# A change to a kernel

A Trainium2 kernel in raw Bass for eight cores. Each change is traced through the code before it is run; then its result is given, and at the end why.

## The inputs

From the reference program:

~~~python
kernel_name = 'mk_seq_postln_d1_jaxref_1024_f4214c'
def setup_inputs(seed: int = 0):
    np.random.seed(seed)
    _w = jnp.asarray
    def _L0_attn_setup():
        import jax, jax.numpy as jnp
        import numpy as np
        INV_SQRT2 = 0.7071067811865476
        def _haar_wavedec(x, level):
            details = []
            a = x
            for _ in range(level):
                e, o = (a[:, :, 0::2, :], a[:, :, 1::2, :])
                details.append((e - o) * INV_SQRT2)
                a = (e + o) * INV_SQRT2
            return [a] + details[::-1]
        def _haar_idwt_step(a, d):
            e = (a + d) * INV_SQRT2
            o = (a - d) * INV_SQRT2
            B, H, Lh, Dh = a.shape
            return jnp.stack([e, o], axis=3).reshape(B, H, 2 * Lh, Dh)
        key = jax.random.key(seed)
        ks = jax.random.split(key, 6)
        B, L, D, H, M = (8, 4096, 1024, 16, 3)
        Dh = D // H
        return {'query': jax.random.normal(ks[0], (B, L, D), jnp.float32), 'W_qkv': jax.random.normal(ks[1], (3 * D, D), jnp.float32) * 0.02, 'b_qkv': jnp.zeros((3 * D,), jnp.float32), 'W_out': jax.random.normal(ks[2], (D, D), jnp.float32) * 0.02, 'b_out': jnp.zeros((D,), jnp.float32), 'weight_q': jax.random.normal(ks[3], (H, M, Dh), jnp.float32), 'weight_v': jax.random.normal(ks[4], (H, M, Dh), jnp.float32)}
    _L0_attn_in = _L0_attn_setup()
    def _L0_ffn_setup():
        import jax, jax.numpy as jnp
        import numpy as np
        DIM = 1024
        HIDDEN = 3072
        SCALE = 1.0 / 127.0
        def _dequant(w_int, dtype):
            return w_int.astype(dtype) * jnp.asarray(SCALE, dtype)
        key = jax.random.key(seed)
        k_x, k_g, k_u, k_d = jax.random.split(key, 4)
        x = jax.random.normal(k_x, (4, 2048, DIM), dtype=jnp.float32)
        w_gate = jax.random.randint(k_g, (HIDDEN, DIM), -127, 128, dtype=jnp.int32)
        w_up = jax.random.randint(k_u, (HIDDEN, DIM), -127, 128, dtype=jnp.int32)
        w_down = jax.random.randint(k_d, (DIM, HIDDEN), -127, 128, dtype=jnp.int32)
        return {'x': x, 'w_gate': w_gate, 'w_up': w_up, 'w_down': w_down}
    _L0_ffn_in = _L0_ffn_setup()
    _d = {
        "L0_attn_query": _L0_attn_in["query"],
        "L0_attn_W_qkv": _L0_attn_in["W_qkv"],
        "L0_attn_b_qkv": _L0_attn_in["b_qkv"],
        "L0_attn_W_out": _L0_attn_in["W_out"],
        "L0_attn_b_out": _L0_attn_in["b_out"],
        "L0_attn_weight_q": _L0_attn_in["weight_q"],
        "L0_attn_weight_v": _L0_attn_in["weight_v"],
        "L0_ffn_w_gate": _L0_ffn_in["w_gate"],
        "L0_ffn_w_up": _L0_ffn_in["w_up"],
        "L0_ffn_w_down": _L0_ffn_in["w_down"],
    }
    _x0 = _d["L0_attn_query"]
    _d["L0_attn_query"] = jax.random.normal(jax.random.fold_in(jax.random.key(seed), 1), (2, 8192, 1024), dtype=_x0.dtype)
    del _x0
    return _d
~~~

## The kernel

This version passes the check below. Parts that the changes do not touch are left out, as marked.

~~~python
import numpy as np
import concourse.bass as bass
import concourse.mybir as mybir
from concourse.bass_utils import run_bass_kernel_spmd
F32 = mybir.dt.float32
BF16 = mybir.dt.bfloat16
I32 = mybir.dt.int32
I8 = mybir.dt.int8
U8 = mybir.dt.uint8
AF = mybir.ActivationFunctionType
ALU = mybir.AluOpType
NCORES = 8
D = 1024
TOK = 2048
NCH = 8
NG = 4
TG = 512
HCN = 24
NQ = 12
S_DEQ = 1.0 / 127.0
S_DEQ2 = S_DEQ * S_DEQ
EPS = 1e-5
NT = 16
NY = 3
NINV = 6
NB = 32
# ... lines 27 to 29 left out
BLOCKS = ([(0, 0), (1, 0), (0, 1), (1, 1)] + [(c, u) for c in range(2, NCH) for u in (0, 1)]
          + [(c, u) for c in range(NCH) for u in (2, 3)])
def _tiles(ap_):
    return ap_.rearrange("p (t i) -> p t i", i=128)
def _wout_bank(t, n):
    return (4 if t <= 6 else (4, 0, 2)[t % 3]) + n
GU_ORDER = ("M5g", "N2g", "M5u", "N2u", "M1g", "M3g", "Q4g", "M1u", "M7g", "N6g", "M3u", "Q4u", "M7u", "N6u")
GU_A = {"g": 6, "u": 2}
GU_B = {"g": 7, "u": 3}
GU_C = {"g": 4, "u": 0}
GU_D = {"g": 5, "u": 1}
NK = HCN // 2
XSLOT = (0, 1, 2, 3, 12, 13, 6, 7, 8, 14, 15, 9, 4, 10, 5, 11)
DN_BANKS = ((6, 7, 4, 5), (2, 3, 0, 1))
def _gu_done(j, name):
    return 14 * j + GU_ORDER.index(name) + 1
def _build_nc():
    nc = bass.Bass("TRN2", target_bir_lowering=False)
    xn_d = nc.dram_tensor("xn", [TOK, D], F32, kind="ExternalInput").ap()
    wq_d = nc.dram_tensor("wq", [NCH, 128, 8 * 128], F32, kind="ExternalInput").ap()
    wv_d = nc.dram_tensor("wv", [NCH, 128, 8 * 128], F32, kind="ExternalInput").ap()
    wo_d = nc.dram_tensor("wo", [NCH, 128, D], F32, kind="ExternalInput").ap()
    wgu_d = nc.dram_tensor("wgu", [NQ, 128, 8 * 512], I8, kind="ExternalInput").ap()
    wd_d = nc.dram_tensor("wd", [128, HCN * D], I8, kind="ExternalInput").ap()
    wfeat_d = nc.dram_tensor("wfeat", [128, NCH * 6], F32, kind="ExternalInput").ap()
    biasp_d = nc.dram_tensor("biasp", [128, NCH * 2], F32, kind="ExternalInput").ap()
    bout_d = nc.dram_tensor("bout", [1, D], F32, kind="ExternalInput").ap()
    y_d = nc.dram_tensor("y", [TOK, D], F32, kind="ExternalOutput").ap()
    AB = 212800
    _resv = nc.alloc_sbuf_tensor("resv", [128, AB], U8)
    BASE = nc.lookup_mloc(_resv).addr
    def at32(name, off, n):
        return nc.alloc_sbuf_tensor_at(name, [128, n], F32, offset=BASE + off).ap()
    def at16(name, off, n):
        return nc.alloc_sbuf_tensor_at(name, [128, n], BF16, offset=BASE + off).ap()
    cons = at32("t_cons", 0, 16)
    bias = at32("t_bias", 64, 16)
# ... lines 67 to 84 left out
    x1n = at16("t_x1n", o_x1n, NT * D)
# ... lines 86 to 98 left out
    a1 = at16("t_a1", o_t + 512, 512).rearrange("p (t i) -> p t i", i=64)
    qb = at16("t_q", o_t + 4096, 4 * TG)
    pr = at16("t_p", o_t + 8192, 2 * 1024)
    haar = at16("t_haar", o_t + 12288, 128)
# ... lines 103 to 105 left out
    def h_block(pair, r, k):
        o = 256 * (pair % 4) + 128 * r
        return h3[:, NK * k:NK * (k + 1), o:o + 128]
    def h_slot(pair, name):
        order = {"s1": 0, "s7": 1, "s6": 2, "free": 3}
        for _ in range(pair % 4):
            order = {"s7": order["free"], "s1": order["s1"], "s6": order["s7"], "free": order["s6"]}
        return hs[:, order[name]]
    def w_block(k, n):
        return wd3[:, NK * k:NK * (k + 1), TG * n:TG * (n + 1)]
    def xblk(kb, gi):
        return x1T[:, 4 * kb:4 * kb + 4, TG * gi:TG * (gi + 1)]
    def x_temp(hh, i):
        if hh == 0:
            return tx[i]
        return x1n[:, 2048 * i:2048 * (i + 1)].rearrange("p (k t) -> p k t", t=TG)
    def x_form(hh, m):
        if m in ("M1", "M3", "Q4"):
            return x_temp(hh, ("M1", "M3", "Q4").index(m))
        return {"M5": xblk(1, 1), "N2": xblk(0, 0), "M7": xblk(1, 0), "N6": xblk(0, 1)}[m]
    w_at = {"M5": 0, "M3": 1, "Q4": 2, "N6": 3, "M7": 4, "N2": 5, "M1": 6}
    pt = at32("t_pt", o_t, 6 * TG)
    def part(j, i):
        if j >= NQ:
            return pt[:, TG * i:TG * (i + 1)]
        o = D * (1, 2, 0)[i // 2] + TG * (i % 2)
        return yb[:, o:o + TG]
    def w_form(j, m, u):
        o = 1024 * w_at[m] + 512 * u
        return wslot[j % 2][:, o:o + 512]
    pb = [nc.alloc_psum_tensor(f"pb{i}", [128, 512], F32).ap() for i in range(8)]
    S = nc.alloc_semaphore
# ... lines 138 to 158 left out
    s_table = S("act_table")
    s_half = S("half_const")
    s_x1 = S("x1n")
    s_x1D = S("x1T")
    s_xt = S("x_sum")
    s_wgu = [S(f"wgu{i}") for i in range(2)]
    s_wf = S("w_sum")
    s_gu = S("gate_up")
    s_p5 = S("m5_copy")
    s_cp = S("corner_copy")
    s_w = S("w_pre")
    s_z = S("z_copy")
    s_fin = S("gate_up_final")
    s_silu = S("silu")
    s_h = S("hidden")
    s_wd = S("wdload")
    s_wp = S("wd_in_place")
    s_tf = S("wd_sum")
    s_hp = S("h_sum")
    s_dn = S("down")
    s_p3 = S("m3_copy")
    s_dw = S("down_pre")
    s_pc = S("down_corner_copy")
    s_zd = S("down_z_copy")
    s_df = S("down_final")
    s_y2 = S("y2")
    s_yn = S("y_norm")
    s_yst = [S(f"ystore{i}") for i in range(NY)]
    def ybt(t):
        return yb[:, D * (t % NY):D * (t % NY + 1)]
    def xrt(t):
        return xr[:, D * XSLOT[t]:D * (XSLOT[t] + 1)]
    def xbft(t):
        return xbf[:, D * (t % 4):D * (t % 4 + 1)]
    def slabt(c, si):
        return slab[:, 1024 * (2 * c + si):1024 * (2 * c + si + 1)]
    def q_buf(b):
        return _tiles(qb[:, TG * (b % 4):TG * (b % 4 + 1)])
    def p_buf(c):
        return _tiles(pr[:, 1024 * (c % 2):1024 * (c % 2 + 1)])
    def sync_prog(e):
        def x_load(t):
            e.dma_start(out=xrt(t), in_=xn_d[128 * t:128 * (t + 1), :]).then_inc(s_x[t], 16)
        for t in range(4):
            x_load(t)
        e.dma_start(out=wfeat, in_=wfeat_d).then_inc(s_wfeat, 16)
        e.dma_start(out=bias, in_=biasp_d).then_inc(s_bias, 16)
        for t in range(4, 8):
            x_load(t)
# ... lines 208 to 212 left out
        for t in range(NT):
# ... lines 214 to 216 left out
            e.dma_start_transpose(out=x1T[:, :, 128 * (t % 8):128 * (t % 8 + 1)],
                                  in_=x1n[:, D * t:D * (t + 1)]).then_inc(s_x1D, 16)
        for t in range(NT):
            if t < NT - 1:
                e.wait_ge(s_yn, t + 1)
                e.dma_start(out=y_d[128 * t:128 * (t + 1), :], in_=ybt(NT + t)).then_inc(s_yst[(NT + t) % NY], 16)
            else:
                for n in range(2):
                    e.wait_ge(s_yn, t + 1 + n)
                    e.dma_start(out=y_d[128 * t:128 * (t + 1), TG * n:TG * (n + 1)],
                                in_=ybt(NT + t)[:, TG * n:TG * (n + 1)]).then_inc(s_yst[(NT + t) % NY], 16)
        for i in range(NY):
            n_st = len([t for t in range(NT) if (NT + t) % NY == i]) + (1 if (2 * NT - 1) % NY == i else 0)
            e.wait_ge(s_yst[i], 16 * n_st)
    def pool_prog(e):
        e.memset(cons[:, 0:1], EPS).then_inc(s_memset, 1)
        e.memset(cons[:, 2:3], -0.5).then_inc(s_half, 1)
        def slab_load(c):
            e.dma_start(out=slabt(c, 0), in_=wq_d[c]).then_inc(s_slab[2 * c], 16)
            e.dma_start(out=slabt(c, 1), in_=wv_d[c]).then_inc(s_slab[2 * c + 1], 16)
        def haar_diag(n, cols, pattern, off, sign):
            e.wait_ge(s_haar, n)
            e.affine_select(out=cols, in_=cols, pattern=pattern, compare_op=ALU.not_equal, fill=sign,
                            base=-off, channel_multiplier=1).then_inc(s_haar, 1)
        def wo_load(kk):
            e.dma_start(out=wo[:, D * kk:D * (kk + 1)], in_=wo_d[kk]).then_inc(s_wo[kk], 16)
        def bias_add(t):
            e.wait_ge(s_x[t], 16)
            e.wait_ge(s_cast, t + 1)
            e.dma_start(out=xrt(t), in_=bout_d.to_broadcast([128, D]),
                        accum_op=ALU.add).then_inc(s_xb[t], 16)
        def wgu_load(j):
            w = wslot[j % 2]
            if j < 2:
                e.wait_ge(s_proj, (48, 60)[j])
            elif j in (NQ, NQ + 1):
                e.wait_ge(s_dn, 7 * 3 + (4, 6)[j - NQ])
            else:
                e.wait_ge(s_gu, _gu_done(j - 2, "Q4u"))
            e.dma_start(out=w[:, 0:3072], in_=wgu_d[j % NQ][:, 0:3072]).then_inc(s_wgu[j % 2], 16)
            if j >= 2:
                e.wait_ge(s_gu, _gu_done(j - 2, "N6u"))
            e.dma_start(out=w[:, 3072:4096], in_=wgu_d[j % NQ][:, 3072:4096]).then_inc(s_wgu[j % 2], 16)
        def rstd_pool(L):
            e.wait_ge(s_ag, L + 1)
            e.tensor_scalar(out=rs[:, L % 2:L % 2 + 1], in0=mv[:, 2 * (L % 2) + 1:2 * (L % 2) + 2], scalar1=EPS,
                            scalar2=None, op0=ALU.add).then_inc(s_rs, 1)
            e.wait_ge(s_rs, 2 * L + 1)
            e.tensor_tensor(out=rs[:, L % 2:L % 2 + 1], in0=rs[:, L % 2:L % 2 + 1], in1=cons[:, 2:3],
                            op=ALU.pow).then_inc(s_rs, 1)
        slab_load(0)
        e.memset(haar, 0.0).then_inc(s_haar, 1)
        for k in range(2):
            haar_diag(1 + k, haar[:, 64:128], [[-1, 64]], 64 * k, 1.0 - 2.0 * k)
        for k in range(4):
            haar_diag(3 + k, haar[:, 32:64], [[-1, 32]], 32 * k, 1.0 - 2.0 * (k % 2))
        for k in range(4):
            haar_diag(7 + k, haar[:, 0:32].rearrange("p (s g) -> p s g", g=16), [[0, 2], [-1, 16]], 32 * k, 1.0)
        for k in range(4):
            haar_diag(11 + 2 * k, haar[:, 0:16], [[-1, 16]], 32 * k + 16, 1.0)
            haar_diag(12 + 2 * k, haar[:, 16:32], [[-1, 16]], 32 * k + 16, -1.0)
        for c in range(1, NCH):
            slab_load(c)
        for kk in range(NCH):
            wo_load(kk)
        for t in range(10):
            bias_add(t)
        wgu_load(0)
        for t in range(10, NT):
            bias_add(t)
        wgu_load(1)
        e.wait_ge(s_half, 1)
        rstd_pool(11)
        def wd_load(q):
            e.wait_ge(s_wout, 2 * NT)
            e.wait_ge(s_x1, 11)
            e.dma_start(out=wd[:, 6 * D * q:6 * D * (q + 1)],
                        in_=wd_d[:, 6 * D * q:6 * D * (q + 1)]).then_inc(s_wd, 16)
        for j in range(2, 2 * NQ):
            wgu_load(j)
            if j in (2, 3):
                wd_load(2 * (j - 2))
                wd_load(2 * (j - 2) + 1)
            elif j in (4, 6, 8, 10):
                rstd_pool(10 + j // 2)
            elif j == NQ + 1:
                rstd_pool(NT + 6)
                rstd_pool(NT + 7)
    def tensor_prog(e):
        def haar_mm(t):
            e.wait_ge(s_cast, t + 1)
            for i in range(2):
                k = 2 * t + i
                if k >= 4:
                    e.wait_ge(s_hev, k - 3)
                for kk in range(4):
                    f = 128 * (4 * i + kk)
                    mm = e.matmul(pb[4 + k % 4][:, 128 * kk:128 * (kk + 1)], xbft(t)[:, f:f + 128], haar,
                                  start=True, stop=True, skip_group_check=True)
                mm.then_inc(s_hm, 1)
        def proj(b):
            c, u = BLOCKS[b]
            e.wait_ge(s_hev, 8 * (u + 1))
            for si in range(2):
                e.wait_ge(s_slab[2 * c + si], 16)
                if b >= 2:
                    if si == 0:
                        e.wait_ge(s_q, 4 * (b - 1))
                    else:
                        e.wait_ge(s_pv, 2 * (b - 1))
                for kk in range(8):
                    mm = e.matmul(pb[2 * (b % 2) + si], slabt(c, si)[:, 128 * kk:128 * (kk + 1)],
                                  xh[:, u // 2, kk, TG * (u % 2):TG * (u % 2 + 1)],
                                  start=(kk == 0), stop=(kk == 7))
                mm.then_inc(s_proj, 1)
        def wout_mm(t, n, ks):
            for kk in ks:
                mm = e.matmul(pb[_wout_bank(t, n)], mix[:, kk * TOK + 128 * t:kk * TOK + 128 * (t + 1)],
                              wo[:, D * kk + TG * n:D * kk + TG * (n + 1)],
                              start=(kk == 0), stop=(kk == 7), skip_group_check=True)
            return mm
        def wout(t):
# ... lines 339 to 342 left out
            for n in range(2):
                if t == 0:
                    e.wait_ge(s_hev, 2 * NT)
                elif t <= 6:
                    e.wait_ge(s_y1, 2 * (t - 1) + n + 1)
                elif t <= 8:
                    e.wait_ge(s_q, 4 * (t + 24))
                    e.wait_ge(s_pv, 2 * (t + 24))
                else:
                    e.wait_ge(s_y1, 2 * (t - 3) + n + 1)
                if t == 8:
                    e.wait_ge(s_mix, NINV * 15)
                    wout_mm(t, n, range(7))
                else:
                    wout_mm(t, n, range(8)).then_inc(s_wout, 1)
            if t == 8:
# ... lines 359 to 381 left out
        def product(j, name):
            m, u = name[0:2], name[2]
            if m == "M5":
                bank, opens = GU_A[u], True
            elif m == "N2":
                bank, opens = GU_B[u], True
            elif m == "M3":
                bank, opens = GU_A[u], False
            elif m == "Q4":
                bank, opens = GU_B[u], False
            elif m == "N6":
                bank, opens = GU_D[u], False
# ... lines 394 to 400 left out
            mm.then_inc(s_gu, 1)
        def down_product(bank, left, right, opens):
            for c in range(NK):
                yield c
                mm = e.matmul(pb[bank], left[:, c], right[:, c], start=(opens and c == 0), stop=(c == NK - 1),
                              skip_group_check=True)
            mm.then_inc(s_dn, 1)
        def down_pair(pair):
            hh, first, second = pair // 4, pair % 4 == 0, pair % 4 == 1
# ... lines 410 to 418 left out
            else:
                e.wait_ge(s_y2, 4 * (pair - 2) + 1)
                e.wait_ge(s_pc, 2 * (pair - 2) + 1)
            for c in down_product(a, h_block(pair, 0, 0), w_block(0, 1), True):
                if first and c == NK - 1:
                    e.wait_ge(s_h, done - 1)
            if not first and not second:
                e.wait_ge(s_y2, 4 * (pair - 2) + 2)
                e.wait_ge(s_pc, 2 * (pair - 2) + 2)
            for c in down_product(b, h_block(pair, 1, 1), w_block(1, 0), True):
                pass
# ... lines 430 to 448 left out
        def quad(j):
            hh, q = j // NQ, j % NQ
            if q == 0:
                e.wait_ge(s_x1D, 128 * (hh + 1))
                if hh == 1:
                    e.wait_ge(s_y2, 12)
                    e.wait_ge(s_pc, 6)
            else:
                e.wait_ge(s_silu, 4 * j)
# ... lines 458 to 460 left out
            if q == 0:
                if hh == 0:
                    e.wait_ge(s_y1, 30)
                else:
                    e.wait_ge(s_y2, 13)
                    e.wait_ge(s_pc, 7)
            else:
                e.wait_ge(s_cp, 4 * j)
            product(j, "M5u")
            if q == 0 and hh == 1:
                e.wait_ge(s_y2, 14)
                e.wait_ge(s_pc, 8)
            product(j, "N2u")
            e.wait_ge(s_w, 2 * j + 1)
# ... lines 475 to 501 left out
    def scalar_prog(e):
        def haar_evict(t):
            for i in range(2):
                k = 2 * t + i
                e.wait_ge(s_hm, k + 1)
                e.activation(out=xh[:, t // 8, 4 * i:4 * i + 4, 128 * (t % 8):128 * (t % 8 + 1)],
                             in_=_tiles(pb[4 + k % 4]), func=AF.Copy, bias=0.0, scale=1.0).then_inc(s_hev, 1)
        def q_evict(b):
            c = BLOCKS[b][0]
# ... lines 511 to 515 left out
            e.activation(out=dst[:, :, 0:16], in_=src[:, :, 0:16], func=AF.Identity,
                         bias=bq8[:, c:c + 1], scale=al3[:, c, 0:1]).then_inc(s_q, 1)
            e.activation(out=dst[:, :, 16:32], in_=src[:, :, 16:32], func=AF.Copy,
                         bias=0.0, scale=al3[:, c, 1:2]).then_inc(s_q, 1)
            e.activation(out=dst[:, :, 32:64], in_=src[:, :, 32:64], func=AF.Copy,
                         bias=0.0, scale=al3[:, c, 2:3]).then_inc(s_q, 1)
            e.activation(out=dst[:, :, 64:128], in_=src[:, :, 64:128], func=AF.Copy,
                         bias=0.0, scale=C_L1).then_inc(s_q, 1)
        def rstd(L):
            e.wait_ge(s_ag, L + 1)
            e.activation(out=rs[:, L % 2:L % 2 + 1], in_=mv[:, 2 * (L % 2) + 1:2 * (L % 2) + 2], func=AF.Ln,
                         bias=cons[:, 0:1], scale=1.0).then_inc(s_rs, 1)
            e.wait_ge(s_rs, 2 * L + 1)
            e.activation(out=rs[:, L % 2:L % 2 + 1], in_=rs[:, L % 2:L % 2 + 1], func=AF.Exp,
                         bias=0.0, scale=-0.5).then_inc(s_rs, 1)
        for t in range(4):
            haar_evict(t)
# ... lines 533 to 549 left out
        for t in range(8, 11):
            rstd(t)
        e.activation(out=cons[:, 3:4], in_=cons[:, 0:1], func=AF.Silu, bias=0.0, scale=1.0).then_inc(s_table, 1)
        def m5_copy(j, i):
            e.wait_ge(s_gu, _gu_done(j, "M5" + "gu"[i]))
            if j == 0:
                e.wait_ge(s_wout, 2 * NT)
            elif j == NQ:
                e.wait_ge(s_dn, 7 * 4)
            else:
                e.wait_ge(s_w, 2 * j - 1 + i)
            e.activation(out=part(j, i), in_=pb[GU_A["gu"[i]]], func=AF.Copy, bias=0.0, scale=1.0).then_inc(s_p5, 1)
        def corner_copy(j, i):
            u = "gu"[i // 2]
            e.wait_ge(s_gu, _gu_done(j, ("M3", "Q4")[i % 2] + u))
            if j == 0:
                e.wait_ge(s_wout, 2 * NT)
            elif j == NQ:
                e.wait_ge(s_dn, 7 * 4)
            else:
                e.wait_ge(s_fin, 4 * j - 3 + (1, 0, 3, 2)[i])
                if i >= 2:
                    e.wait_ge(s_h, 4 * j - 5 + i)
            e.activation(out=part(j, 2 + i), in_=pb[(GU_A, GU_B)[i % 2][u]], func=AF.Copy,
                         bias=0.0, scale=1.0).then_inc(s_cp, 1)
        def z_copy(j, i):
            u = "gu"[i]
            e.wait_ge(s_gu, _gu_done(j, "M1" + u))
            if i == 1 and j > 0:
                e.wait_ge(s_h, 4 * j)
            if j == 0:
                e.wait_ge(s_y1, 32 - 4 * i)
            elif j == NQ:
                e.wait_ge(s_y2, 12 + 4 * i)
            e.activation(out=pb[GU_D[u]], in_=pb[GU_C[u]], func=AF.Copy, bias=0.0, scale=-1.0).then_inc(s_z, 1)
        def silu(j, i, bank):
            if j > 0:
                e.wait_ge(s_h, 4 * (j - 1) + i + 1)
            if j == NQ:
                e.wait_ge(s_dn, 7 * 4)
            e.activation(out=sg[i], in_=pb[bank], func=AF.Silu, bias=0.0, scale=S_DEQ).then_inc(s_silu, 1)
        def m3_copy(pair):
            t = 2 * pair
            e.wait_ge(s_dn, 7 * pair + 1)
            if pair % 4 == 0:
                e.wait_ge(s_w, 2 * NQ * (pair // 4 + 1))
            if t >= NY:
                e.wait_ge(s_yst[(NT + t) % NY], 16 * (t // NY))
            e.activation(out=ybt(NT + t)[:, 0:TG], in_=pb[DN_BANKS[pair % 2][0]], func=AF.Copy,
                         bias=0.0, scale=1.0).then_inc(s_p3, 1)
        def down_corner(pair, i):
            t = 2 * pair + i
            e.wait_ge(s_dn, 7 * pair + (3, 5)[i])
            if i == 0:
                e.wait_ge(s_dw, pair + 1)
            elif t >= NY:
                e.wait_ge(s_yst[(NT + t) % NY], 16 * (t // NY))
            e.activation(out=ybt(NT + t)[:, TG * i:TG * (i + 1)], in_=pb[DN_BANKS[pair % 2][i]], func=AF.Copy,
                         bias=0.0, scale=1.0).then_inc(s_pc, 1)
        def down_z(pair):
            cc, d = DN_BANKS[pair % 2][2:4]
            e.wait_ge(s_dn, 7 * pair + 4)
            if pair % 4 == 1:
                e.wait_ge(s_h, 4 * NQ * (pair // 4 + 1))
            elif pair % 4 >= 2:
                e.wait_ge(s_y2, 4 * (pair - 2) + 4)
            e.activation(out=pb[d], in_=pb[cc], func=AF.Copy, bias=0.0, scale=1.0).then_inc(s_zd, 1)
        for hh in range(2):
            for q in range(NQ):
                j = NQ * hh + q
                m5_copy(j, 0)
                m5_copy(j, 1)
                z_copy(j, 0)
                corner_copy(j, 0)
                silu(j, 0, GU_A["g"])
                corner_copy(j, 1)
                z_copy(j, 1)
                silu(j, 1, GU_B["g"])
                e.wait_ge(s_fin, 4 * j + 1)
                silu(j, 2, GU_C["g"])
                corner_copy(j, 2)
                e.wait_ge(s_fin, 4 * j + 2)
                silu(j, 3, GU_D["g"])
                corner_copy(j, 3)
            e.activation(out=cons[:, 4 + hh:5 + hh], in_=cons[:, 0:1], func=AF.Ln,
                         bias=cons[:, 0:1], scale=1.0).then_inc(s_table, 1)
            m3_copy(4 * hh)
            for pair in range(4 * hh, 4 * hh + 4):
# ... lines 638 to 646 left out
            if hh == 0:
                e.activation(out=cons[:, 6:7], in_=cons[:, 0:1], func=AF.Silu, bias=0.0, scale=1.0).then_inc(s_table, 1)
    def vector_prog(e):
        def cast(t):
            e.wait_ge(s_x[t], 16)
            if t >= 4:
                e.wait_ge(s_hm, 2 * (t - 3))
            e.tensor_copy(xbft(t), xrt(t)).then_inc(s_cast, 1)
        def alphas():
            e.wait_ge(s_wfeat, 16)
            for j, cst in ((0, C_L3), (1, C_L3), (2, C_L2)):
                e.scalar_tensor_tensor(out=al3[:, :, j], in0=wf3[:, :, j], scalar=cst,
                                       in1=wf3[:, :, 3 + j], op0=ALU.mult, op1=ALU.mult).then_inc(s_alpha, 1)
            e.wait_ge(s_bias, 16)
            e.tensor_scalar(out=bv8, in0=bias3[:, :, 1], scalar1=8.0, scalar2=None,
                            op0=ALU.mult).then_inc(s_alpha, 1)
            e.wait_ge(s_alpha, 4)
            e.scalar_tensor_tensor(out=bq8, in0=bias3[:, :, 0], scalar=8.0, in1=al3[:, :, 0],
                                   op0=ALU.mult, op1=ALU.mult).then_inc(s_alpha, 1)
        def qv_product(b):
# ... lines 667 to 671 left out
            dst = p_buf(c)[:, 4 * (u % 2):4 * (u % 2) + 4, :]
            vsrc = _tiles(pb[2 * (b % 2) + 1])
            qsrc = q_buf(b)
            e.scalar_tensor_tensor(out=dst[:, :, 0:16], in0=vsrc[:, :, 0:16], scalar=bv8[:, c:c + 1],
                                   in1=qsrc[:, :, 0:16], op0=ALU.add, op1=ALU.mult).then_inc(s_pv, 1)
            e.tensor_tensor(out=dst[:, :, 16:128], in0=vsrc[:, :, 16:128], in1=qsrc[:, :, 16:128],
                            op=ALU.mult).then_inc(s_pv, 1)
        def inverse(c, half):
# ... lines 680 to 682 left out
            e.tensor_tensor(out=a2[:, :, 0:16], in0=p[:, :, 0:16], in1=p[:, :, 16:32],
                            op=ALU.add).then_inc(s_mix, 1)
            e.tensor_tensor(out=a2[:, :, 16:32], in0=p[:, :, 0:16], in1=p[:, :, 16:32],
                            op=ALU.subtract).then_inc(s_mix, 1)
            e.wait_ge(s_mix, n + 2)
            e.tensor_tensor(out=a1[:, :, 0:32], in0=a2, in1=p[:, :, 32:64], op=ALU.add).then_inc(s_mix, 1)
            e.tensor_tensor(out=a1[:, :, 32:64], in0=a2, in1=p[:, :, 32:64], op=ALU.subtract).then_inc(s_mix, 1)
            m = _tiles(mix[:, c * TOK + 1024 * half:c * TOK + 1024 * (half + 1)])
            e.wait_ge(s_mix, n + 4)
            e.tensor_tensor(out=m[:, :, 0:64], in0=a1, in1=p[:, :, 64:128], op=ALU.add).then_inc(s_mix, 1)
            e.tensor_tensor(out=m[:, :, 64:128], in0=a1, in1=p[:, :, 64:128], op=ALU.subtract).then_inc(s_mix, 1)
        def yt(L):
            return xrt(L) if L < NT else ybt(L)
        def bn_half(L, n, done, count):
            st = bst[:, 12 * (L % 2):12 * (L % 2 + 1)]
            e.wait_ge(done, count)
            e.bn_stats(out=st[:, 6 * n:6 * (n + 1)], in_=yt(L)[:, TG * n:TG * (n + 1)]).then_inc(s_bn, 1)
        def bn_join(L):
            e.wait_ge(s_bn, 2 * L + (3 if L >= NT and L % 2 == 0 else 2))
            e.bn_aggr(out=mv[:, 2 * (L % 2):2 * (L % 2 + 1)], in_=bst[:, 12 * (L % 2):12 * (L % 2 + 1)]).then_inc(s_ag, 1)
        def stats(L, done):
            for n in range(2):
                bn_half(L, n, done, 2 * L + n + 1)
            bn_join(L)
        def normalise(L, dst, lo, hi, done):
            if lo == 0:
                e.wait_ge(s_rs, 2 * L + 2)
            e.tensor_scalar(out=dst, in0=yt(L)[:, lo:hi], scalar1=mv[:, 2 * (L % 2):2 * (L % 2) + 1],
                            scalar2=rs[:, L % 2:L % 2 + 1], op0=ALU.subtract, op1=ALU.mult).then_inc(done, 1)
        def x1_norm(t):
            normalise(t, x1n[:, D * t:D * (t + 1)], 0, D, s_x1)
        def y_norm(t):
            normalise(NT + t, ybt(NT + t), 0, D, s_yn)
        def w_sum(j, i):
            w = wslot[j % 2].rearrange("p (s f) -> p s f", f=1024)
            if i == 0:
                e.wait_ge(s_wgu[j % 2], 32 * (j // 2 + 1))
                if j in (NQ, NQ + 1):
                    e.wait_ge(s_dn, 7 * 3 + (4, 7)[j - NQ])
                if j >= 2:
                    e.wait_ge(s_gu, _gu_done(j - 2, "N6u"))
                e.tensor_tensor(out=w[:, 4:6], in0=w[:, 0:4:3], in1=w[:, 2:3].to_broadcast([128, 2, 1024]),
                                op=ALU.add).then_inc(s_wf, 1)
            elif i == 1:
                e.wait_ge(s_wf, 3 * j + 1)
                e.tensor_tensor(out=w[:, 0:4:3], in0=w[:, 0:4:3], in1=w[:, 1:2].to_broadcast([128, 2, 1024]),
                                op=ALU.add).then_inc(s_wf, 1)
            else:
                if j == NQ:
                    e.wait_ge(s_dn, 7 * 3 + 6)
                e.tensor_tensor(out=w[:, 6], in0=w[:, 1], in1=w[:, 2], op=ALU.subtract).then_inc(s_wf, 1)
        def wd_in_place(i):
            c = slice(4 * (i % 3), 4 * (i % 3) + 4)
            e.wait_ge(s_wd, 64)
            out, b = ((w_block(0, 1), w_block(1, 1)), (w_block(1, 0), w_block(0, 0)))[i // 3]
            e.tensor_tensor(out=out[:, c], in0=out[:, c], in1=b[:, c], op=ALU.subtract).then_inc(s_wp, 1)
        def wd_sum(hh, s, i):
            c = slice(4 * i, 4 * i + 4)
            if s == 0:
                e.wait_ge(s_wd, 64)
                e.wait_ge(s_gu, _gu_done(NQ * (hh + 1) - 2, "N6u"))
                a, b = w_block(0, 0), w_block(1, 1)
            else:
                e.wait_ge(s_gu, _gu_done(NQ * (hh + 1) - 1, "N6u"))
                e.wait_ge(s_h, 4 * NQ * (hh + 1))
                e.wait_ge(s_wp, 6)
                e.wait_ge(s_tf, 9 * hh + i + 1)
                a, b = (w_block(1, 0), w_block(0, 1))[s - 1], tf[:, 0]
            e.tensor_tensor(out=tf[:, s, c], in0=a[:, c], in1=b[:, c], op=ALU.add).then_inc(s_tf, 1)
        def h_sum(pair, i):
            hh = pair // 4
            n = 5 * pair
            if pair % 4 == 0:
                e.wait_ge(s_gu, _gu_done(NQ * (hh + 1) - 1, "N6u"))
                e.wait_ge(s_h, 4 * NQ * (hh + 1) - 1)
                if pair > 0:
                    e.wait_ge(s_dn, 7 * pair)
            else:
                e.wait_ge(s_h, 4 * NQ * (hh + 1))
                e.wait_ge(s_dn, 7 * (pair - 1) + (0, 0, 4, 6, 6)[i])
            if i in (1, 4):
                e.wait_ge(s_hp, n + i)
            blocks = {(r, k): h_block(pair, r, k) for r in range(2) for k in range(2)}
            out, a, b = ((h_slot(pair, "s7"), blocks[0, 1], blocks[1, 1]), (blocks[0, 1], blocks[0, 1], blocks[0, 0]),
                         (h_slot(pair, "s1"), blocks[0, 0], blocks[1, 1]),
                         (h_slot(pair, "s6"), blocks[1, 0], blocks[0, 0]),
                         (blocks[1, 0], blocks[1, 0], blocks[1, 1]))[i]
            e.tensor_tensor(out=out, in0=a, in1=b, op=ALU.subtract if i in (0, 3) else ALU.add).then_inc(s_hp, 1)
        def down_pre(pair):
            a, b, cc, d = DN_BANKS[pair % 2]
            e.wait_ge(s_dn, 7 * pair + 2)
            e.wait_ge(s_p3, pair + 1)
            if pair % 4 == 0:
                e.wait_ge(s_silu, 4 * NQ * (pair // 4 + 1))
            elif pair % 4 == 1:
                e.wait_ge(s_z, 2 * NQ * (pair // 4 + 1))
            else:
                e.wait_ge(s_zd, pair - 1)
            e.tensor_tensor(out=pb[cc], in0=pb[b], in1=ybt(NT + 2 * pair)[:, 0:TG], op=ALU.add).then_inc(s_dw, 1)
        def down_final(pair, i):
            bank = pb[DN_BANKS[pair % 2][2 + i]]
            e.wait_ge(s_dn, 7 * pair + 6 + i)
            e.wait_ge(s_pc, 2 * pair + 1 + i)
            e.tensor_tensor(out=bank, in0=bank, in1=ybt(NT + 2 * pair + i)[:, TG * i:TG * (i + 1)],
                            op=ALU.subtract).then_inc(s_df, 1)
        def down_out(pair, i):
            t, n = ((2 * pair, 1), (2 * pair + 1, 0), (2 * pair, 0), (2 * pair + 1, 1))[i]
            if i < 2:
                e.wait_ge(s_pc, 2 * pair + 1 + i)
                if t >= NY:
                    e.wait_ge(s_yst[(NT + t) % NY], 16 * (t // NY))
            else:
                e.wait_ge(s_df, 2 * pair + i - 1)
            e.scalar_tensor_tensor(out=ybt(NT + t)[:, TG * n:TG * (n + 1)], in0=pb[DN_BANKS[pair % 2][i]],
                                   scalar=S_DEQ2, in1=x1n[:, D * t + TG * n:D * t + TG * (n + 1)],
                                   op0=ALU.mult, op1=ALU.add).then_inc(s_y2, 1)
        def down_stats(pair, i):
            t, n = ((2 * pair, 1), (2 * pair + 1, 0), (2 * pair, 0), (2 * pair + 1, 1))[i]
            bn_half(NT + t, n, s_y2, 4 * pair + i + 1)
        def x_sum(hh, i):
            e.wait_ge(s_x1D, 128 * (hh + 1))
            if hh == 0 and i == 0:
                e.wait_ge(s_mix, NINV * 16)
            if hh == 1 and i < 3:
                e.wait_ge(s_y2, 12)
            if i >= 3:
                e.wait_ge(s_xt, 5 * hh + i)
            out, a, b = ((x_temp(hh, 0), xblk(0, 0), xblk(1, 1)), (x_temp(hh, 1), xblk(0, 1), xblk(1, 1)),
                         (x_temp(hh, 2), xblk(1, 0), xblk(0, 0)), (xblk(1, 0), xblk(1, 0), xblk(1, 1)),
                         (xblk(0, 1), xblk(0, 0), xblk(0, 1)))[i]
            e.tensor_tensor(out=out, in0=a, in1=b, op=ALU.subtract if i in (1, 2) else ALU.add).then_inc(s_xt, 1)
        def w_pre(j, i):
            u = "gu"[i]
            e.wait_ge(s_gu, _gu_done(j, "N2" + u))
            e.wait_ge(s_p5, 2 * j + 1 + i)
            if i == 0 and j > 0:
                e.wait_ge(s_silu, 4 * j)
            elif i == 1 and j > 0:
                e.wait_ge(s_h, 4 * j - 1)
            if j == 0:
                e.wait_ge(s_y1, 2 * NT)
            elif j == NQ:
                e.wait_ge(s_zd, 3 + i)
            e.tensor_tensor(out=pb[GU_C[u]], in0=pb[GU_B[u]], in1=part(j, i), op=ALU.subtract).then_inc(s_w, 1)
        def final(j, i):
            u = "gu"[i // 2]
            e.wait_ge(s_gu, _gu_done(j, ("M7", "N6")[i % 2] + u))
            e.wait_ge(s_cp, 4 * j + 2 * (i // 2) + 2)
            bank = pb[(GU_C, GU_D)[i % 2][u]]
            e.tensor_tensor(out=bank, in0=bank, in1=part(j, 2 + 2 * (i // 2) + 1 - i % 2),
                            op=ALU.subtract).then_inc(s_fin, 1)
        def h_mult(j, i):
            hc = j % NQ + (0, NQ, 0, NQ)[i]
            gi = (1, 0, 0, 1)[i]
            e.wait_ge(s_silu, 4 * j + i + 1)
            if i < 2:
                e.wait_ge(s_cp, 4 * j + 3 + i)
                up = part(j, 4 + i)
            else:
                e.wait_ge(s_fin, 4 * j + i + 1)
                up = pb[(GU_C, GU_D)[i - 2]["u"]]
            e.tensor_tensor(out=h[:, hc * 1024 + gi * TG:hc * 1024 + (gi + 1) * TG],
                            in0=up, in1=sg[i], op=ALU.mult).then_inc(s_h, 1)
        def y1_add(t):
            e.wait_ge(s_xb[t], 16)
            for n in range(2):
                e.wait_ge(s_wout, 2 * t + n + 1)
                e.tensor_tensor(out=xrt(t)[:, TG * n:TG * (n + 1)], in0=pb[_wout_bank(t, n)],
                                in1=xrt(t)[:, TG * n:TG * (n + 1)], op=ALU.add).then_inc(s_y1, 1)
        for t in range(4):
            cast(t)
# ... lines 854 to 880 left out
        for t in range(8, NT):
# ... lines 882 to 884 left out
            if t < 10:
                stats(t, s_y1)
            elif t == 10:
                x_sum(0, 0)
            elif t < 13:
                x_sum(0, 2 * t - 21)
                x_sum(0, 2 * t - 20)
            elif t == 13:
                stats(10, s_y1)
            elif t == 14:
                x1_norm(10)
                stats(11, s_y1)
        for hh in range(2):
            for q in range(NQ):
                j = NQ * hh + q
                if j == NQ:
# ... lines 901 to 903 left out
                    bn_join(NT + 7)
                else:
                    w_pre(j, 0)
                    if q > 0:
                        h_mult(j - 1, 3)
                    w_pre(j, 1)
                if q < NQ - 1:
                    for i in range(3):
                        w_sum(j + 1, i)
                else:
                    for i in range(3):
                        wd_sum(hh, 0, i)
                if j in (NQ, NQ + 1):
                    y_norm(6 + j - NQ)
                if 1 <= j < 10 and j % 2:
                    x1_norm(11 + j // 2)
                elif 1 <= j < 10:
                    stats(11 + j // 2, s_y1)
                if j in (3, 5, 7, 9):
                    wd_in_place((j - 3) // 2)
                elif j in (10, 11):
                    wd_in_place(j - 6)
                final(j, 0)
                final(j, 1)
                if q == 0 and hh == 1:
                    e.wait_ge(s_dn, 7 * 4)
                h_mult(j, 0)
                h_mult(j, 1)
                final(j, 2)
                if q < NQ - 1:
                    final(j, 3)
                    h_mult(j, 2)
            first = 4 * hh
            h_mult(j, 2)
            h_sum(first, 0)
            h_sum(first, 1)
            final(j, 3)
            h_mult(j, 3)
            h_sum(first, 2)
            down_pre(first)
            h_sum(first, 3)
            h_sum(first, 4)
            for i in range(3):
                wd_sum(hh, 1, i)
            down_out(first, 0)
            down_stats(first, 0)
            for i in range(3):
                wd_sum(hh, 2, i)
            down_out(first, 1)
            down_stats(first, 1)
            down_final(first, 0)
            down_out(first, 2)
            down_stats(first, 2)
            bn_join(NT + 2 * first)
            h_sum(first + 1, 0)
            h_sum(first + 1, 1)
            down_final(first, 1)
            down_out(first, 3)
            down_stats(first, 3)
            bn_join(NT + 2 * first + 1)
            h_sum(first + 1, 2)
            down_pre(first + 1)
            h_sum(first + 1, 3)
            h_sum(first + 1, 4)
            y_norm(2 * first)
            y_norm(2 * first + 1)
            for pair in range(first + 1, first + 4):
                more = pair < first + 3
                if pair > first + 1:
                    y_norm(2 * pair - 1)
                    down_pre(pair)
                if more:
                    h_sum(pair + 1, 0)
                    h_sum(pair + 1, 1)
                elif hh == 0:
                    x_sum(1, 0)
                    x_sum(1, 1)
                down_out(pair, 0)
                down_stats(pair, 0)
                if more:
                    h_sum(pair + 1, 2)
                elif hh == 0:
                    for i in range(2, 5):
                        x_sum(1, i)
                down_out(pair, 1)
                down_stats(pair, 1)
                if pair == 3:
                    for i in range(3):
                        w_sum(NQ, i)
                down_final(pair, 0)
                down_out(pair, 2)
                if pair == 3:
                    w_pre(NQ, 0)
                else:
                    down_stats(pair, 2)
                    bn_join(NT + 2 * pair)
                    if more:
                        h_sum(pair + 1, 3)
                    y_norm(2 * pair)
                down_final(pair, 1)
                down_out(pair, 3)
                if pair == 3:
                    w_pre(NQ, 1)
                else:
                    down_stats(pair, 3)
                    bn_join(NT + 2 * pair + 1)
                if more:
                    h_sum(pair + 1, 4)
            if hh == 1:
                t = NT - 1
                normalise(NT + t, ybt(NT + t)[:, 0:TG], 0, TG, s_yn)
                normalise(NT + t, ybt(NT + t)[:, TG:D], TG, D, s_yn)
    with nc.Block() as block:
        block.sync(sync_prog)
        block.scalar(scalar_prog)
        block.tensor(tensor_prog)
        block.vector(vector_prog)
        block.gpsimd(pool_prog)
    return nc
def _pack_lhsT(w_t, n_out_chunks):
    d_in, d_out = w_t.shape
    k = d_in // 128
    a = w_t.reshape(k, 128, n_out_chunks, 128)
    return np.ascontiguousarray(a.transpose(2, 1, 0, 3)).reshape(n_out_chunks, 128, k * 128)
# ... lines 1028 to 1040 left out
    def _to_i8(a):
        assert a.dtype == np.int32 and a.dtype.byteorder in ("=", "<")
        return np.ascontiguousarray(a.view(np.int8)[..., 0::4])
# ... lines 1044 to 1051 left out
    def _per_partition(a):
        return np.ascontiguousarray(a.reshape(NCH, 128, -1).transpose(1, 0, 2)).reshape(128, -1)
# ... lines 1054 to 1059 left out
def kernel(**inputs):
    x = np.asarray(inputs["L0_attn_query"], dtype=np.float32)
    common = _host_pack(inputs)
    _BREV = [0, 4, 2, 6, 1, 5, 3, 7]
    xt = x.reshape(16384 // 128, 16, 8, D)[:, :, _BREV, :].transpose(0, 2, 1, 3).reshape(16384, D)
    nc = _build_nc()
    in_maps = [dict(common, xn=np.ascontiguousarray(xt[i * TOK:(i + 1) * TOK])) for i in range(NCORES)]
    res = run_bass_kernel_spmd(nc, in_maps, core_ids=list(range(NCORES)))
    out = np.concatenate([np.asarray(res.results[i]["y"]) for i in range(NCORES)], axis=0)
    out = out.reshape(16384 // 128, 8, 16, D).transpose(0, 2, 1, 3)[:, :, _BREV, :]
    return np.ascontiguousarray(out.reshape(2, 8192, D).astype(np.float32))
~~~

## The check

Each version is built for the chip and then run in the instruction-level simulator with its race detector on. The run must end, and the outputs must be finite and agree with the reference within bounds. A version can fail by a data race, a semaphore race, a deadlock, NaN or inf, wrong values, a read of memory that it has not written, or a refusal by the build. The simulator fills memory that was never written with NaN and refuses most reads of bytes that still belong to an earlier tile.

## Change 1, to the kernel above

~~~diff
--- before.py
+++ after.py
@@ -180,7 +180,7 @@
     s_dw = S("down_pre")
     s_pc = S("down_corner_copy")
     s_zd = S("down_z_copy")
-    s_df = S("down_final")
+    s_dr = S("down_residual")
     s_y2 = S("y2")
     s_yn = S("y_norm")
     s_yst = [S(f"ystore{i}") for i in range(NY)]
@@ -264,6 +264,12 @@
             e.wait_ge(s_rs, 2 * L + 1)
             e.tensor_tensor(out=rs[:, L % 2:L % 2 + 1], in0=rs[:, L % 2:L % 2 + 1], in1=cons[:, 2:3],
                             op=ALU.pow).then_inc(s_rs, 1)
+        def down_residual(pair, i):
+            t = 2 * pair + i
+            out = ybt(NT + t)[:, TG * i:TG * (i + 1)]
+            e.wait_ge(s_pc, 2 * pair + 1 + i)
+            e.tensor_tensor(out=out, in0=out, in1=x1n[:, D * t + TG * i:D * t + TG * (i + 1)],
+                            op=ALU.add).then_inc(s_dr, 1)
         slab_load(0)
         e.memset(haar, 0.0).then_inc(s_haar, 1)
         for k in range(2):
@@ -293,6 +299,13 @@
             e.dma_start(out=wd[:, 6 * D * q:6 * D * (q + 1)],
                         in_=wd_d[:, 6 * D * q:6 * D * (q + 1)]).then_inc(s_wd, 16)
         for j in range(2, 2 * NQ):
+            if j == NQ:
+                for pair in range(3):
+                    down_residual(pair, 0)
+                    down_residual(pair, 1)
+                down_residual(3, 0)
+            elif j == NQ + 1:
+                down_residual(3, 1)
             wgu_load(j)
             if j in (2, 3):
                 wd_load(2 * (j - 2))
@@ -302,6 +315,9 @@
             elif j == NQ + 1:
                 rstd_pool(NT + 6)
                 rstd_pool(NT + 7)
+        for pair in range(4, 8):
+            down_residual(pair, 0)
+            down_residual(pair, 1)
     def tensor_prog(e):
         def haar_mm(t):
             e.wait_ge(s_cast, t + 1)
@@ -605,7 +621,7 @@
             elif t >= NY:
                 e.wait_ge(s_yst[(NT + t) % NY], 16 * (t // NY))
             e.activation(out=ybt(NT + t)[:, TG * i:TG * (i + 1)], in_=pb[DN_BANKS[pair % 2][i]], func=AF.Copy,
-                         bias=0.0, scale=1.0).then_inc(s_pc, 1)
+                         bias=0.0, scale=-S_DEQ2).then_inc(s_pc, 1)
         def down_z(pair):
             cc, d = DN_BANKS[pair % 2][2:4]
             e.wait_ge(s_dn, 7 * pair + 4)
@@ -778,13 +794,8 @@
                 e.wait_ge(s_z, 2 * NQ * (pair // 4 + 1))
             else:
                 e.wait_ge(s_zd, pair - 1)
+                e.wait_ge(s_y2, 4 * (pair - 2) + 3)
             e.tensor_tensor(out=pb[cc], in0=pb[b], in1=ybt(NT + 2 * pair)[:, 0:TG], op=ALU.add).then_inc(s_dw, 1)
-        def down_final(pair, i):
-            bank = pb[DN_BANKS[pair % 2][2 + i]]
-            e.wait_ge(s_dn, 7 * pair + 6 + i)
-            e.wait_ge(s_pc, 2 * pair + 1 + i)
-            e.tensor_tensor(out=bank, in0=bank, in1=ybt(NT + 2 * pair + i)[:, TG * i:TG * (i + 1)],
-                            op=ALU.subtract).then_inc(s_df, 1)
         def down_out(pair, i):
             t, n = ((2 * pair, 1), (2 * pair + 1, 0), (2 * pair, 0), (2 * pair + 1, 1))[i]
             if i < 2:
@@ -792,9 +803,11 @@
                 if t >= NY:
                     e.wait_ge(s_yst[(NT + t) % NY], 16 * (t // NY))
             else:
-                e.wait_ge(s_df, 2 * pair + i - 1)
-            e.scalar_tensor_tensor(out=ybt(NT + t)[:, TG * n:TG * (n + 1)], in0=pb[DN_BANKS[pair % 2][i]],
-                                   scalar=S_DEQ2, in1=x1n[:, D * t + TG * n:D * t + TG * (n + 1)],
+                e.wait_ge(s_dn, 7 * pair + 4 + i)
+                e.wait_ge(s_dr, 2 * pair + i - 1)
+            out = ybt(NT + t)[:, TG * n:TG * (n + 1)]
+            e.scalar_tensor_tensor(out=out, in0=pb[DN_BANKS[pair % 2][i]], scalar=S_DEQ2,
+                                   in1=x1n[:, D * t + TG * n:D * t + TG * (n + 1)] if i < 2 else out,
                                    op0=ALU.mult, op1=ALU.add).then_inc(s_y2, 1)
         def down_stats(pair, i):
             t, n = ((2 * pair, 1), (2 * pair + 1, 0), (2 * pair, 0), (2 * pair + 1, 1))[i]
@@ -823,6 +836,7 @@
                 e.wait_ge(s_y1, 2 * NT)
             elif j == NQ:
                 e.wait_ge(s_zd, 3 + i)
+                e.wait_ge(s_y2, 11 + 4 * i)
             e.tensor_tensor(out=pb[GU_C[u]], in0=pb[GU_B[u]], in1=part(j, i), op=ALU.subtract).then_inc(s_w, 1)
         def final(j, i):
             u = "gu"[i // 2]
@@ -951,13 +965,11 @@
                 wd_sum(hh, 2, i)
             down_out(first, 1)
             down_stats(first, 1)
-            down_final(first, 0)
             down_out(first, 2)
             down_stats(first, 2)
             bn_join(NT + 2 * first)
             h_sum(first + 1, 0)
             h_sum(first + 1, 1)
-            down_final(first, 1)
             down_out(first, 3)
             down_stats(first, 3)
             bn_join(NT + 2 * first + 1)
@@ -990,7 +1002,6 @@
                 if pair == 3:
                     for i in range(3):
                         w_sum(NQ, i)
-                down_final(pair, 0)
                 down_out(pair, 2)
                 if pair == 3:
                     w_pre(NQ, 0)
@@ -1000,7 +1011,6 @@
                     if more:
                         h_sum(pair + 1, 3)
                     y_norm(2 * pair)
-                down_final(pair, 1)
                 down_out(pair, 3)
                 if pair == 3:
                     w_pre(NQ, 1)
~~~

### Trace

**Step 1. Hunks, in order.**
1. Semaphore `s_df` becomes `s_dr`, so the count of semaphores is unchanged.
2. Pool gains `down_residual(pair, i)`: on a half of `ybt(NT+t)`, it adds the same half of x1n tile t, waits on `s_pc` and increments `s_dr`.
3. At j=12, Pool runs residuals (0,0) to (2,1) and then (3,0) before `wgu_load(12)`. At j=13 it runs (3,1) before `wgu_load(13)`.
4. After the loop, Pool runs the residuals of pairs 4 to 7.
5. `down_corner` has scale `-S_DEQ2` in place of 1.0.
6. `down_pre`, for pair%4 >= 2, gains a wait `s_y2 >= 4*(pair-2)+3`. `down_final` is removed.
7. `down_out` for i >= 2 waits on `s_dn` and `s_dr`, and its `in1` becomes its own output.
8. `w_pre(NQ, i)` gains `s_y2 >= 11+4*i`.
9. The four calls of `down_final` go.

**Step 2. Arithmetic.** The old result for i=2,3 was (bank - corner)*S_DEQ2 + x1n. The new chain writes -S_DEQ2*corner on ScalarE, adds x1n on Pool, then forms bank*S_DEQ2 + that.
- Does each half match? `down_corner(pair,0)` writes tile 2*pair, columns 0:512. `down_out` with i=2 has (t,n)=(2*pair,0), the same columns.
- `down_corner(pair,1)` writes tile 2*pair+1, columns 512:1024, and i=3 has (2*pair+1,1).
- The residual uses t=2*pair+i and TG*i, identical.

Does anything else printed use the unscaled corner? `down_pre` reads `ybt(...)[:, 0:TG]`, but that is the value from `m3_copy`, still with scale 1.0. `down_corner(pair,0)` waits on `s_dw >= pair+1`, so it overwrites only after that read. The values agree up to fp32 rounding.

**Step 3. Operand legality.** Pool's operands are `ybt`, a view of `yb` in SBUF, and `x1n`, bf16 in SBUF. No PSUM operand appears; the Trainium skill's PSUM page bars GpSimd from PSUM, and here that does not apply. The ordinary elementwise path computes in fp32. `down_out` takes one PSUM tensor and one SBUF tensor, within the rule of at most one PSUM tensor input. Reading and writing the same `out` with the same access pattern is the form `y1_add` uses; each element is read at the position it is written, so no shifted overlap exists.

**Step 4. Waits lost with `down_final`.** It waited for `s_dn >= 7*pair+6+i` (i=0,1) and `s_pc >= 2*pair+1+i`.
- New `down_out`, i=2: `s_dn >= 7*pair+6`. For i=3: `7*pair+7`. These are the same values.
- `s_pc` is now waited by Pool, and `s_dr >= 2*pair+i-1` carries it: i=2 needs 2*pair+1, i=3 needs 2*pair+2. Pair 0 gives 1 and 2; pair 3 gives 7 and 8; pair 7 gives 15 and 16.
- Pool issues the residuals in exactly that order, so the counts name the right ones. Only Pool increments `s_dr`.

Pool cores may drift apart between instructions, so can count 2 arrive before residual 1 is done? Each core serves its instructions in order, and an instruction completes when all eight cores are done; the two residuals of a pair write disjoint halves. `s_dr >= 2*pair+2` cannot arrive with the earlier one unfinished.

**Step 5. PSUM reuse.** Banks cc and d are now only read by Vector after the products.
- cc of pair 0 is bank 4, read by `down_out(0,2)`, which is s_y2 = 3. `down_pre(2)` writes bank 4 and now waits for 4*0+3 = 3. For pair 7 the wait is 4*5+3 = 23, the count of `down_out(5,2)`.
- d of pair 0 is bank 5, read by the i=3 output, s_y2 = 4; `down_z(2)` waits for 4*0+4 = 4.
- `w_pre(12,0)` writes GU_C["g"] = 4, last read by `down_out(2,2)`, count 11. `w_pre(12,1)` writes bank 0, last read by `down_out(3,2)`, count 15. Both match 11+4*i.
- `z_copy(12,i)` writes banks 5 and 1 after s_y2 12 and 16, the i=3 outputs of pairs 2 and 3.

All added Vector waits concern counts from earlier Vector instructions, so none can block. The waits inside `down_pair` are partly left out; the printed ones use `s_y2`, `s_pc` and `s_h`, whose meaning is unchanged.

**Step 6. x1n.** Who writes what Pool reads? `x1_norm` writes tile t; `s_x1` leads to the transposes, `s_x1D` to TensorE's `quad`, then `s_dn`, `down_corner` and `s_pc`. (The sync wait is in left-out lines; independently, `s_dw` comes from Vector late in its in-order stream.)

Who overwrites it? `x_temp(1, i)` is `x1n[:, 2048*i:2048*(i+1)]`, for i=0..2 columns 0 to 6143, tiles 0 to 5. `x_sum(1,0)` is issued before pair 3's outputs and waits for `s_y2 >= 12`. Count 12 is `down_out(2,3)`, which waited for `s_dr >= 6`, the six residuals of pairs 0 to 2. So tiles 0 to 5 are read out. Residuals of pair 3 read tiles 6 and 7, columns 6144 to 8191, outside the temporaries. Tiles 8 to 15 in the second half are never used as temporaries in the printed code.

**Step 7. ybt slots.** There are NY=3 slots. `m3_copy(pair)` and `down_corner(pair,1)` wait for `s_yst` of the slot, so stored data has left. Pool writes after that via `s_pc`. Vector's output follows `s_dr`, `bn_half` follows `s_y2`, `y_norm` follows, and the store follows `s_yn`. `down_out(pair,0)` touches columns 512:1024 of tile 2*pair while Pool may touch 0:512: disjoint.

With `part(11, i)` in `yb`, could residual (0,0) meet a read? It follows s_pc 1, then s_dw 1, and `down_pre(0)` comes after `h_mult(11,3)` on Vector. No meeting is left.

**Step 8. Can Pool's order deadlock?** Before j=12, Pool finished `wgu_load(11)`, which needs quad 9 only.
- Residual (0,0) needs s_pc 1, from products of pair 0 and `down_pre(0)`: nothing from weights 12. Vector then needs s_dr 1.
- Residual (3,0) needs s_pc 7: `s_dn >= 24` and `s_dw >= 4`. `down_pre(3)` is issued at the top of Vector's pair 3 iteration, before `w_sum(12, ...)`.
- `w_sum(12,0)` blocks on `s_wgu[0] >= 224`; Pool passes (3,0) and issues `wgu_load(12)`, which needs s_dn 25 and quad 10. No loop.
- `down_out(3,2)` needs s_dr 7, already posted. Residual (3,1) needs s_pc 8, from `s_dn >= 26` and the store of tile 4 (t=7, slot 2). Tile 4's `y_norm(4)` is issued in pair 2's iteration, before this.
- `down_out(3,3)` needs s_dr 8; then `w_pre(12,1)`.
- `wgu_load(13)` needs s_dn 27 and quad 11. `rstd_pool(22)` and `rstd_pool(23)` stay behind it, as before.

Had (3,1) stood before `wgu_load(12)`, the order would deserve more care; as placed, each wait looks back only. In the second half, `wgu_load(23)` needs only quad 21, and residuals 4 to 7 then run freely.

**Step 9. Weighing.** No fault follows from the printed lines. The riskiest new access is Pool's read of x1n tiles 0 to 5 against `x_sum(1, ...)`, closed by `e.wait_ge(s_y2, 12)` behind `e.wait_ge(s_dr, 2 * pair + i - 1)`. What remains is the left-out scalar and tensor lines. The forecast is a pass.

Verdict before the run: it passes the check (chance of passing: 90 in 100).

### Result

The version passed the check. It also gave the right result on a Trainium2 chip.

## Why change 1 passed

A near version failed with a data race:

~~~text
RaceCondition: Single-core race (core 0)
WRITE(pb0) without proper synchronization with prior op READ(pb0) which is DVE instruction #526, but this WRITE is only synchronized with DVE instructions through #524.
Prior Instruction I-6212 : DVE TensorScalarPtr out=[dt.float32@t_yb_69_set+1024:[[3072, 128], [1, 512]]] in=[dt.float32@pb0_set:[[512, 128], [1, 512]], 0.00006200012400024799, dt.float32@t_yb_69_set+1024:[[3072, 128], [1, 512]]] op0=AluOpType.mult reverse0=False op1=AluOpType.add reverse1=False apply_transpose=False is_tensor_scalar_addr=False is_scalar_tensor_tensor=True is_tensor_tensor_scan=False negate_second_output=False  update:S[y2]++1
[cut]
~~~

From that version to this one:

~~~diff
--- before.py
+++ after.py
@@ -795,4 +795,5 @@
             else:
                 e.wait_ge(s_zd, pair - 1)
+                e.wait_ge(s_y2, 4 * (pair - 2) + 3)
             e.tensor_tensor(out=pb[cc], in0=pb[b], in1=ybt(NT + 2 * pair)[:, 0:TG], op=ALU.add).then_inc(s_dw, 1)
         def down_out(pair, i):
@@ -836,4 +837,5 @@
             elif j == NQ:
                 e.wait_ge(s_zd, 3 + i)
+                e.wait_ge(s_y2, 11 + 4 * i)
             e.tensor_tensor(out=pb[GU_C[u]], in0=pb[GU_B[u]], in1=part(j, i), op=ALU.subtract).then_inc(s_w, 1)
         def final(j, i):
~~~

The easiest place to break was PSUM bank 0, at the start of the second FFN half. In the passing version `w_pre(12, 1)` overwrites it only after `e.wait_ge(s_y2, 11 + 4 * i)`, which is 15, the count of `down_out(3, 2)`, its last reader.

The near version's message names that reader. It reads pb0, and its output is also its input, at element 1024 of `yb` (slot 1, first half), so it is an i=2 output. Bank 0 needs an odd pair, and among those only pair 3 gives (16+6)%3 = 1. The cut message does not name the writer; the next printed write of bank 0 is `w_pre(12, 1)`, and of the added waits only its 15 is the count of that read.

Before the change, `down_out(3, 3)` waited for `s_df` 8 from `down_final(3, 1)`, which Vector issues after `down_out(3, 2)`. The replacement waits for `s_dn` and `s_dr`, which say nothing of that read, and the printed TensorE wait stops at `s_y2` 14.

The rule comes from the message: Vector order alone does not cover the rewrite.

The other added waits look redundant: `w_pre(12, 0)` follows `s_y2` 12 through TensorE, and `down_pre` follows `y_norm` through `m3_copy`'s store wait.

The trace in hindsight. Step 5 decided it: bank 0, last reader `down_out(3,2)`, count 15, matched by 11+4.

Step 5 also has a false sentence: "All added Vector waits concern counts from earlier Vector instructions". The new `down_out` waits on `s_dn` and `s_dr` are met by TensorE and Pool; only the `s_y2` waits fit. Step 8 covers the Pool chain.

Step 4 matched the removed waits but left out the ordering that `s_df` 8 gave against `w_pre(12, 1)`; step 5 closes the bank anyway.

Step 6 leaned on a left-out sync line, and steps 5 and 9 on left-out TensorE and scalar lines. The pass settles those doubts for the simulator, and the chip run gave the right result.

To carry over. When an in-place PSUM pass and its semaphore are removed, check whether that wait also ordered an earlier same-engine read of another bank before its next overwrite, and recount the wait that now covers it.
